# A change to a kernel

A Trainium2 kernel in raw Bass. Each change is traced through the code before it is run; then its result is given, and at the end why.

## The inputs

The reference program's inputs, by name, type and shape:

~~~text
x: float32 [2, 192, 64, 64]
L0_conv_w_qkv: float32 [576, 192]
L0_conv_b_qkv: float32 [576]
L0_conv_w_dw: float32 [576, 1, 3, 3]
L0_conv_b_dw: float32 [576]
L0_conv_w_proj: float32 [192, 192]
L0_conv_b_proj: float32 [192]
L0_conv_temperature: float32 [4, 1, 1]
L1_conv_ln_w: float32 [192]
L1_conv_ln_b: float32 [192]
L1_conv_Wq: float32 [192, 192]
L1_conv_Wk: float32 [192, 192]
L1_conv_Wv: float32 [192, 192]
L1_conv_w1: float32 [1]
L1_conv_w2: float32 [1]
~~~

## The kernel

This version passes the check below. Parts that the changes do not touch are left out, as marked.

~~~python
from contextlib import ExitStack
import concourse.bass as bass
from concourse import mybir
F32 = mybir.dt.float32
F16 = mybir.dt.float16
F32R = mybir.dt.float32r
ALU = mybir.AluOpType
ACT = mybir.ActivationFunctionType
AX_X = mybir.AxisListType.X
B, C, HH, WW = 2, 192, 64, 64
N = HH * WW
HEADS, HD = 4, 48
CT, CP = 2, 96
P = 128
HALF = 64
KR = HALF + HD
CH = 512
NCH = N // CH
KT = N // P
NB = 1024
NBL = N // NB
# ... lines 22 to 28 stand in the diff
MOVES = 16 * (4 + 4 + 2 + 4)
TILES_PAIR = 3
# ... lines 31 to 41 stand in the diff
            return ctx.enter_context(nc.sbuf_tensor(name, shape, dt))
        def sem(name):
            return ctx.enter_context(nc.semaphore(name))
        NT = B * CT
        xin = sb("gn_x", [CP, NT, N])
# ... lines 47 to 58 left out
        vec = sem("gn_vec")
# ... lines 60 to 65 left out
        with nc.Block() as block:
# ... lines 67 to 77 left out
            def _(pool):
# ... lines 79 to 81 left out
                pool.tensor_tensor(y[:, :], var[:, :], half[:, :], ALU.pow).then_inc(powed, 1)
            @block.tensor
            def _(pe):
                pe.wait_ge(group_in, 16)
                for k, src in enumerate((mean, var)):
                    pe.wait_ge(asked, k + 1)
                    pe.matmul(ps[0:CP, k, 0:NT], group[:, :], src[:, :], start=True, stop=True).then_inc(summed, 1)
            @block.vector
            def _(dve):
                n = [0]
                def link(ins):
                    n[0] += 1
                    ins.then_inc(vec, 1)
                    dve.wait_ge(vec, n[0])
# ... lines 96 to 106 left out
                link(dve.tensor_tensor(dev[:, :], dev[:, :], dev[:, :], ALU.mult))
                dve.tensor_tensor(var[:, :], mv[:, :, 1], dev[:, :], ALU.add).then_inc(asked, 1)
                dve.wait_ge(summed, 2)
                dve.wait_ge(asked, 2)
                dve.tensor_scalar(var[:, :], ps[0:CP, 1, 0:NT], 1e-5, None, ALU.add).then_inc(pow_asked, 1)
                dve.wait_ge(powed, 2)
                dve.wait_ge(pow_asked, 1)
                link(dve.scalar_tensor_tensor(out=t[:, :], in0=var[:, :], scalar=-0.5, in1=y[:, :], op0=ALU.mult, op1=ALU.mult))
                link(dve.tensor_tensor(t[:, :], t[:, :], y[:, :], ALU.mult))
                link(dve.scalar_tensor_tensor(out=y[:, :], in0=t[:, :], scalar=1.5, in1=y[:, :], op0=ALU.add, op1=ALU.mult))
                for i in range(NT):
                    dve.tensor_scalar(xin[:, i, :], xin[:, i, :], mean[:, i:i + 1], y[:, i:i + 1],
                                      ALU.subtract, ALU.mult).then_inc(z_made, 1)
class Uses:
    def __init__(self, base):
        self.base, self.n = base, 0
    def next(self):
        self.n += 1
        return self.base + self.n - 1, (self.n - 1) % 2
def layer0(nc, z_dram, w_qkv, vecs, temperature, consts, ss_dram, rn_dram, o_dram):
    with ExitStack() as ctx:
        def sb(name, shape, dt=F32):
            return ctx.enter_context(nc.sbuf_tensor(name, shape, dt))
        def psum(name, shape):
            return ctx.enter_context(nc.psum_tensor(name, shape, F32))
        def sem(name):
            return ctx.enter_context(nc.semaphore(name))
        ZS = 4
        z = sb("z", [CP, ZS, CT, CH])
        w = sb("w", [CP, TILES_PAIR, CT, P])
        vec = sb("vec", [P, TILES_PAIR, TAPS + 2])
        pad = sb("pad", [KR, PW, PW])
# ... lines 139 to 144 stand in the diff
        mhalf = sb("mhalf", [P, 2, KT])
        u = sb("u", [KR, NB])
        hi = sb("hi", [KR, 2, NB], F16)
        lo = sb("lo", [KR, 2, NB], F16)
        q_a = sb("q_a", [P, 2, N], F16)
        k_a = sb("k_a", [P, 2, N], F16)
        q_b = sb("q_b", [P, 2, N // 2], F16)
        k_b = sb("k_b", [P, 2, N], F16)
        vt = sb("vt", [P, 2, KT, HALF])
        prob = sb("prob", [P, PR, NB])
        acc_s = sb("acc_s", [P, CH])
        rden = sb("rden", [P, CH])
        o_s = sb("o_s", [P, 2, CH])
        ident = sb("ident", [P, P])
        ones_blk = sb("ones_blk", [P, P])
# ... lines 160 to 166 stand in the diff
        z_in = [sem(f"z_in{i}") for i in range(ZS)]
        w_in = [sem(f"w_in{i}") for i in range(TILES_PAIR)]
        const_in = sem("const_in")
        help_full = sem("help_full")
        help_free = sem("help_free")
        conv_op = sem("conv_op")
        sq_done = sem("sq_done")
        ss_out = sem("ss_out")
# ... lines 175 to 177 left out
        norm_op = sem("norm_op")
# ... lines 179 to 183 left out
        cur_set = sem("cur_set")
        scores = sem("scores")
        exped = sem("exped")
        pv_done = sem("pv_done")
        acc_free = sem("acc_free")
        o_op = sem("o_op")
        o_out = sem("o_out")
        o_stored = sem("o_stored")
# ... lines 192 to 197 stand in the diff
            @block.sync
            def _(sp):
                sp.dma_start(ident[:, :], consts["ident"]).then_inc(const_in, 16)
                sp.dma_start(ones_blk[:, :], consts["ones_blk"]).then_inc(const_in, 16)
                sp.dma_start(den_sel[:, :], consts["den_sel"]).then_inc(const_in, 16)
                sp.dma_start(temp[:, :], temperature.partition_broadcast(P)).then_inc(const_in, 16)
                def load_w(slot, tile):
                    sp.dma_start(w[:, slot, :, :].rearrange("p c (h o) -> p c h o", h=2)[:, :, :, 0:HD],
                                 w_qkv[tile]).then_inc(w_in[slot], 16)
                    for h in range(2):
                        sp.dma_start(vec[h * HALF:h * HALF + HD, slot, :], vecs[tile, h]).then_inc(w_in[slot], 16)
                def load_z(chunks, tile, batch, taken):
                    for c in chunks:
                        if taken is not None:
                            sp.wait_ge(help_full, taken + c % ZS)
                        sp.dma_start(z[:, c % ZS, :, :],
                                     z_dram[batch, :, c * CH:(c + 1) * CH].rearrange("(t p) n -> p t n", p=CP)
                                     ).then_inc(z_in[c % ZS], 16)
                def store_block(g, j):
                    sp.wait_ge(o_op, NBL * g + j + 2)
                    for h in range(2):
                        sp.dma_start(o_dram[g, :, j * NB + h * CH:j * NB + (h + 1) * CH],
                                     o_s[h * HALF:h * HALF + HD, j % 2, :]).then_inc(o_out, 16)
                    sp.wait_ge(o_out, 32 * (NBL * g + j + 1))
# ... lines 222 to 233 stand in the diff
                        sp.dma_start(sq[h * HALF:h * HALF + HD, :],
                                     rn_dram[h:h + 1, :].partition_broadcast(HD)).then_inc(rn_in, 16)
                def split_out(slot, k, scores_needed):
                    if scores_needed is not None:
                        sp.wait_ge(scores, scores_needed)
                    for c in range(4):
# ... lines 240 to 242 left out
                        for dst, src in ((q_a[0:HD], hi[0:HD]), (q_a[HD:2 * HD], hi[0:HD]), (k_a[0:HD], hi[HALF:KR]),
                                         (k_a[2 * HD:P], hi[HALF:HALF + REST])):
                            sp.dma_start(dst[:, slot, cols], src[:, c % 2, :]).then_inc(split_in[c % 2], 16)
                        for r in range(4):
                            sp.dma_start(k_b[r * REST:r * REST + TAIL, slot, cols], hi[HALF + REST:KR, c % 2, :]).then_inc(split_in[c % 2], 16)
                        sp.wait_ge(lo_done, 4 * k + c + 1)
                        for dst, src in ((k_a[HD:2 * HD], lo[HALF:KR]), (q_a[2 * HD:P], lo[0:REST])):
                            sp.dma_start(dst[:, slot, cols], src[:, c % 2, :]).then_inc(split_in[c % 2], 16)
# ... lines 251 to 254 left out
                sp.wait_ge(zero_set, 1)
                for t in range(TILES_PAIR):
                    load_w(t, t)
# ... lines 258 to 266 stand in the diff
                    if not last:
# ... lines 268 to 279 stand in the diff
                    base, g = base + USE_EVEN, g + 1
# ... lines 281 to 297 stand in the diff
                with sp.Fori(0, PAIRS - 1) as i:
                    pair(i, False)
                pair(PAIRS - 1, True)
            @block.gpsimd
            def _(pool):
# ... lines 303 to 308 stand in the diff
                pool.memset(vt[:, :, :, HD:HD + 1], 1.0).then_inc(vt_set, 1)
                def prepare(k, convs):
                    pool.wait_ge(conv_op, CONV_OPS * convs)
                    for c in range(4):
                        cols = slice(c * NB, (c + 1) * NB)
                        pool.tensor_tensor(sq[:, cols], qk[:, cols], qk[:, cols], ALU.mult).then_inc(sq_done, 1)
                    pool.wait_ge(norm_asked, k + 1)
                    pool.tensor_tensor(nry[:, :, :], nrm[:, :, :], mhalf[:, :, :], ALU.pow).then_inc(powed, 1)
                    for c in range(4):
# ... lines 318 to 323 stand in the diff
                    if not last:
                        prepare(2 * i + 2, 3 * i + 4)
                with pool.Fori(0, PAIRS - 1) as i:
# ... lines 327 to 329 left out
            def _(act):
                def head(slot, g):
                    act.wait_ge(cur_set, g + 1)
                    for a in range(STEPS):
                        act.wait_ge(scores, 2 * (STEPS * g + a) + 2)
# ... lines 335 to 341 stand in the diff
                    head(1, 2 * i + 1)
                    head(0, 2 * i + 2)
                head(1, 2 * PAIRS - 1)
            @block.tensor
            def _(pe):
                def project(slot, tile, c, use):
                    n, bank = use
                    helper_free(n)
                    pe.wait_ge(z_in[c % ZS], 16 * (2 * tile + c // ZS + 1))
                    for t in range(CT):
                        ins = pe.matmul(ps_h[0:KR, bank, :], w[:, slot, t, 0:KR], z[:, c % ZS, t, :],
                                        start=(t == 0), stop=(t == CT - 1))
                    ins.then_inc(help_full, 1)
# ... lines 355 to 366 stand in the diff
                    for m4 in range(4):
                        m = q * 4 + m4
                        ins = pe.transpose(ps_h[:, bank, m4 * P:m4 * P + KR], vv[:, m * P:(m + 1) * P], ident[0:KR, 0:KR])
                    ins.then_inc(help_full, 1)
                def denominators(g, j, use):
                    n, bank = use
                    helper_free(n)
                    pe.wait_ge(acc_free, NBL * g + j + 3)
                    pe.matmul(ps_h[:, bank, :], den_sel[:, :], acc_s[:, :], start=True, stop=True).then_inc(help_full, 1)
                uses = Uses(0)
                pe.wait_ge(const_in, 16 * NCONST)
# ... lines 378 to 385 stand in the diff
                pe.wait_ge(conv_op, CONV_OPS * 2)
                for q in range(8):
                    transpose_v(q, uses.next())
                def score(slot, g, a):
# ... lines 390 to 392 left out
                    for n in (a, a + 1):
                        j, m = n // KT, n % KT
                        pe.wait_ge(exped, STEPS * g + n + 1)
# ... lines 396 to 405 left out
                def head(slot, g, base, prep, last=False):
                    uses = Uses(base)
                    def weigh(a):
                        j, m = a // KT, a % KT
                        pe.wait_ge(exped, STEPS * g + a + 3)
                        if m == 0:
                            pe.wait_ge(acc_free, NBL * g + j + 1)
                        for h in range(2):
                            ins = pe.matmul(ps_a[h * HALF:(h + 1) * HALF, j % 2, :], vt[:, slot, m, :],
                                            prob[:, a % PR, h * CH:(h + 1) * CH], start=(m == 0), stop=(m == KT - 1))
                        ins.then_inc(pv_done, 1)
                    for a in range(0, STEPS, 2):
                        if a + 2 < STEPS:
                            score(slot, g, a + 2)
                        elif not last:
                            score(1 - slot, g + 1, 0)
                        if a == 0:
                            pe.wait_ge(help_free, base - 1)
                        weigh(a)
                        weigh(a + 1)
                        for n in (a, a + 1):
                            j, m = n // KT, n % KT
                            prep(j, m, uses)
                            if j >= 1 and m == DEN_AT[j]:
                                denominators(g, j - 1, uses.next())
                    denominators(g, NBL - 1, uses.next())
                def even(i):
                    def prep(j, m, uses):
                        if j == 0 and m in range(3, 19, 2):
# ... lines 435 to 444 stand in the diff
                        if last:
                            return
                        if j == 0 and m in range(3, 19, 2):
# ... lines 448 to 455 stand in the diff
                            project(1, 3 * i + 4, m - 22, uses.next())
                        if j == 3 and m in range(16, 32, 2):
                            if m == 16:
                                pe.wait_ge(conv_op, CONV_OPS * (3 * i + 5))
                            transpose_v((m - 16) // 2, uses.next())
                    head(1, 2 * i + 1, USE_FIRST + i * USE_PAIR + USE_EVEN, prep, last)
                pe.wait_ge(help_free, USE_FIRST)
# ... lines 463 to 469 left out
            def _(dve):
                def full(n):
                    dve.wait_ge(help_full, n + 1)
                def evac_project(slot, c, use):
                    n, bank = use
                    full(n)
# ... lines 476 to 520 stand in the diff
                        elif not (isinstance(k, int) and k == 0):
                            dve.wait_ge(lo_done, 4 * k)
                        for h in range(2):
                            r = slice(h * HALF, h * HALF + HD)
                            ins = dve.tensor_tensor(u[r, :], qk[r, cols], sq[r, cols], ALU.mult)
                        ins.then_inc(unit_op, 1)
                        dve.wait_ge(unit_op, 8 * k + 2 * c + 1)
                        if c >= 2 or not (isinstance(k, int) and k == 0):
                            dve.wait_ge(split_in[c % 2], MOVES * (2 * k + c // 2))
                        dve.tensor_copy(hi[:, c % 2, :], u[:, :]).then_inc(unit_op, 1)
                def evac_vt(slot, q, use):
                    n, bank = use
                    full(n)
                    dve.tensor_copy(vt[:, slot, q * 4:(q + 1) * 4, 0:HD],
                                    ps_h[:, bank, :].rearrange("p (m d) -> p m d", d=P)[:, :, slot * HALF:slot * HALF + HD]
                                    ).then_inc(help_free, 1)
                def set_cur(slot, g):
# ... lines 538 to 545 stand in the diff
                    dve.tensor_copy(acc_s[:, :], ps_a[:, j % 2, :]).then_inc(acc_free, 1)
                def finish(g, j, use):
                    n, bank = use
                    full(n)
                    dve.reciprocal(rden[:, :], ps_h[:, bank, :]).then_inc(help_free, 1)
                    dve.wait_ge(help_free, n + 1)
                    dve.wait_ge(o_stored, NBL * g + j + 1)
                    dve.tensor_tensor(o_s[:, j % 2, :], acc_s[:, :], rden[:, :], ALU.mult).then_inc(o_op, 1)
                dve.sem_inc(acc_free, 2)
                dve.sem_inc(o_op, 1)
                dve.wait_ge(const_in, 16 * NCONST)
                dve.tensor_scalar(tabs[:, :], temp[:, :], -1.0, None, ALU.mult).then_inc(vstep, 1)
# ... lines 558 to 584 stand in the diff
                def even(i):
                    uses = Uses(USE_FIRST + i * USE_PAIR)
                    g = 2 * i
                    set_cur(1, g + 1)
                    dve.wait_ge(w_in[2], 48 * (i + 1))
                    for c in range(8):
                        evac_project(2, c, uses.next())
# ... lines 592 to 602 stand in the diff
                    dve.wait_ge(pv_done, STEPS * g + 1)
                    for q in range(8):
                        evac_vt(1, q, uses.next())
                    copy_acc(g, 3)
                    finish(g, 3, uses.next())
                def odd(i, last):
                    uses = Uses(USE_FIRST + i * USE_PAIR + USE_EVEN)
                    g = 2 * i + 1
                    if not last:
                        set_cur(0, g + 1)
                        dve.wait_ge(w_in[0], 48 * (i + 2))
                        for c in range(8):
                            evac_project(0, c, uses.next())
                        conv(0, qk, 3 * i + 3, uses.base + uses.n)
# ... lines 617 to 634 stand in the diff
                        dve.wait_ge(pv_done, STEPS * g + 1)
                        for q in range(8):
                            evac_vt(0, q, uses.next())
                    copy_acc(g, 3)
                    finish(g, 3, uses.next())
# ... lines 640 to 644 left out
def layer1(nc, x, o_dram, weights, consts, m_dram, r_dram, res_dram, q_dram, out):
    with ExitStack() as ctx:
        def sb(name, shape, dt=F32, scope=None):
            return (scope or ctx).enter_context(nc.sbuf_tensor(name, shape, dt))
        def psum(name, shape):
            return ctx.enter_context(nc.psum_tensor(name, shape, F32))
        def sem(name):
            return ctx.enter_context(nc.semaphore(name))
        QB = 1024
        NQ = N // QB
# ... lines 655 to 663 left out
        gp = sb("gp", [P, CT, N])
        g = gp[0:CP, :, :]
        prob = [gp[:, s, :] for s in range(2)]
        vb = sb("vb", [P, N])
        rn = sb("rn", [P, N])
# ... lines 669 to 692 left out
        sums = sb("sums", [P, 2, NQ])
# ... lines 694 to 699 left out
        with ExitStack() as first:
            xg = sb("xg", [CP, CT, N], F32, first)
            o_buf = sb("o_buf", [CP, 4, CT, CH], F32, first)
            x_buf = sb("x_buf", [CP, 4, CT, CH], F32, first)
            sq_buf = sb("sq_buf", [CP, 2, CT, CH], F32, first)
        kst = sb("kst", [P, RT, N], F32R)
# ... lines 706 to 749 left out
        exped = sem("exped1")
# ... lines 751 to 771 left out
        with nc.Block() as block:
            @block.sync
            def _(sp):
                for dst, src in ((wp, weights["wp"]), (wq, weights["wq"]), (wk, weights["wk"]), (wv, weights["wv"])):
                    sp.dma_start(dst[:, :, :], src).then_inc(const_in, 16)
# ... lines 777 to 782 left out
                def image(b):
                    if b:
                        sp.wait_ge(w_done, 4 + NG * RB * b)
                    for c in range(NCH):
# ... lines 787 to 790 left out
                        for buf, src in ((o_buf, o_dram[b]), (x_buf, x[b])):
                            sp.dma_start(buf[:, s, :, :],
                                         src[:, cols].rearrange("(t p) n -> p t n", p=CP)).then_inc(chunk_in[s], 16)
# ... lines 794 to 815 left out
                    def store_q(c):
# ... lines 817 to 819 left out
                        for part in range(2):
                            for copy in range(2):
                                r0 = (2 * part + copy) * C
                                sp.dma_start(q_dram[r0:r0 + C, cols].rearrange("(t p) n -> p t n", p=CP),
# ... lines 824 to 831 left out
                    def load_q(row, s):
                        sp.wait_ge(s_full, b * USE + PRO + NQ * (row - 1))
                        sp.dma_start(qs[:, s, :, :].bitcast(F32), q_dram[:, bass.ds(row * P, P)].rearrange("(t p) n -> p t n", p=P)
                                     ).then_inc(qs_in[s], 16)
                    def load_res(row, s):
                        sp.wait_ge(ot_stored, RB * b + row + 1)
                        sp.dma_start(res[:, s, :, :], res_dram[b, :, bass.ds(row * P, P)].rearrange("(t p) n -> p t n", p=CP)
                                     ).then_inc(res_in[s], 16)
                    def store(row, s, at=2):
                        sp.wait_ge(t_free, TR + turn(b, row + 1, at) + 1)
                        sp.dma_start(out[b, :, bass.ds(row * P, P)].rearrange("(t p) n -> p t n", p=CP),
# ... lines 843 to 863 left out
                for b in range(B):
                    image(b)
            @block.gpsimd
            def _(pool):
# ... lines 868 to 870 left out
                pool.tensor_tensor(mix[:, 6:7], mix[:, 5:6], mhalf[:, 0:1], ALU.pow).then_inc(powed, 1)
                for b in range(B):
                    pool.wait_ge(pow_asked, 2 * b + 2)
                    pool.tensor_tensor(gst[:, 3, :], gst[:, 2, :], mhalf[0:CP, 0:CT], ALU.pow).then_inc(powed, 1)
                    pool.wait_ge(g_made, CT * b + CT)
                    for c in range(NCH):
                        cols = slice(c * CH, (c + 1) * CH)
                        pool.tensor_tensor(xg[:, :, cols], xg[:, :, cols], g[:, :, cols], ALU.add).then_inc(xg_made, 1)
                    pool.wait_ge(pow_asked, 2 * b + 3)
                    pool.tensor_tensor(ty[:, :], tv[:, :], mhalf[:, :], ALU.pow).then_inc(powed, 1)
# ... lines 881 to 885 left out
            def _(act):
                act.wait_ge(const_in, 16 * NCONST)
                act.activation(mix[:, 0:2], mixw[:, :], ACT.Exp).then_inc(mix_exp, 1)
                for b in range(B):
# ... lines 890 to 915 left out
                    def relu(row, s, c, first=False):
                        cols = slice(c * QB, (c + 1) * QB)
                        act.wait_ge(mx_op, MX * (RB * b + row) + 2 * c + 1)
                        if not first:
# ... lines 920 to 925 left out
                    def exp_piece(row, s, c, at=None):
# ... lines 927 to 929 left out
                        act.activation(prob[s][:, c * QB:(c + 1) * QB], ps_s[:, c % 2, :], ACT.Exp,
                                       bias=nbias[:, s, c:c + 1], scale=mix[:, 6:7],
                                       accum_out=sums[:, s, c:c + 1]).then_inc(exped, 1)
                    def factors(row, s):
                        act.wait_ge(mx_op, MX * (RB * b + row) + MX)
                        act.activation(fac[:, s, :], nbias[:, s, :], ACT.Exp,
                                       bias=nbmin[:, s:s + 1], scale=-1.0).then_inc(fac_made, 1)
# ... lines 937 to 940 left out
                    def slot(t, s, q, new, old, last):
# ... lines 942 to 984 left out
            def _(pe):
# ... lines 986 to 992 left out
                for b in range(B):
# ... lines 994 to 998 left out
                    if b:
                        pe.wait_ge(exped, NQ * RB * b)
# ... lines 1001 to 1010 left out
                    for j, src in enumerate((0, 2)):
                        pe.wait_ge(stat, (STAT + NCH) * b + NCH + (2 if j == 0 else 6))
                        pe.matmul(ps_o[0:CP, j * 8:j * 8 + CT], group[:, :], gst[:, src, :], start=True, stop=True).then_inc(f_full, 1)
# ... lines 1014 to 1041 left out
                    def score_half(row, s, j, u, first=False):
# ... lines 1043 to 1045 left out
                        if h == 0:
                            if first and c < 2:
                                pe.wait_ge(s_free, b * PRO + 2 + PRO)
                            else:
                                pe.wait_ge(exped, NQ * (RB * b + row) + c - 1)
# ... lines 1051 to 1106 left out
            def _(dve):
# ... lines 1108 to 1117 left out
                mix_step(dve.tensor_tensor(mix[:, 2:3], mix[:, 0:1], mix[:, 1:2], ALU.add))
                mix_step(dve.reciprocal(mix[:, 3:4], mix[:, 2:3]))
                mix_step(dve.tensor_scalar(mix[:, 4:6], mix[:, 0:2], mix[:, 3:4], None, ALU.mult))
# ... lines 1121 to 1123 left out
                mix_step(dve.scalar_tensor_tensor(out=mtmp[:, 0:1], in0=mix[:, 5:6], scalar=-0.5, in1=mix[:, 6:7], op0=ALU.mult, op1=ALU.mult))
                mix_step(dve.tensor_tensor(mtmp[:, 1:2], mtmp[:, 0:1], mix[:, 6:7], ALU.mult))
                mix_step(dve.scalar_tensor_tensor(out=mix[:, 6:7], in0=mtmp[:, 1:2], scalar=1.5, in1=mix[:, 6:7], op0=ALU.add, op1=ALU.mult))
                mix_step(dve.tensor_tensor(mix[:, 7:8], mix[:, 5:6], mix[:, 6:7], ALU.mult))
                dve.wait_ge(f_full, 1)
                dve.tensor_scalar(wqk[:, :, :], ps_o[0:CP, 0:CT * C].rearrange("p (t c) -> p t c", t=CT), mix[0:CP, 7:8], None,
                                  ALU.mult).then_inc(wqk_set, 1)
                for b in range(B):
# ... lines 1132 to 1141 left out
                    for c in range(NCH):
# ... lines 1143 to 1145 left out
                        for t in range(CT):
                            ins = dve.scalar_tensor_tensor(out=xg[:, t, cols], in0=ps_s[0:CP, i, t * CH:(t + 1) * CH],
                                                           scalar=pvec[:, t, 0:1], in1=x_buf[:, s, t, :],
                                                           op0=ALU.add, op1=ALU.add)
# ... lines 1150 to 1161 left out
                    stat_step(dve.tensor_tensor(gst[:, 1, :], gst[:, 1, :], gst[:, 1, :], ALU.mult))
                    stat_step(dve.tensor_tensor(gst[:, 2, :], gst[:, 1, :], mv[:, :, 1], ALU.add))
                    dve.wait_ge(f_full, 1 + FUSE * b + 2)
                    dve.tensor_scalar(gst[:, 2, :], ps_o[0:CP, 8:8 + CT], 1e-5, None, ALU.add).then_inc(pow_asked, 1)
                    dve.wait_ge(pow_asked, 2 * b + 2)
                    dve.wait_ge(powed, 2 * b + 3)
                    stat_step(dve.scalar_tensor_tensor(out=gst[:, 4, :], in0=gst[:, 2, :], scalar=-0.5, in1=gst[:, 3, :],
                                                       op0=ALU.mult, op1=ALU.mult))
                    stat_step(dve.tensor_tensor(gst[:, 4, :], gst[:, 4, :], gst[:, 3, :], ALU.mult))
                    dve.scalar_tensor_tensor(out=gst[:, 3, :], in0=gst[:, 4, :], scalar=1.5, in1=gst[:, 3, :],
                                             op0=ALU.add, op1=ALU.mult).then_inc(g_ready, 1)
                    dve.wait_ge(g_ready, b + 1)
                    for t in range(CT):
                        dve.tensor_scalar(g[:, t, :], xg[:, t, :], gst[:, 0, t:t + 1], gst[:, 3, t:t + 1],
                                          ALU.subtract, ALU.mult).then_inc(g_made, 1)
# ... lines 1177 to 1192 left out
                    dve.tensor_scalar(tv[:, :], tv[:, :], 1e-5, None, ALU.add).then_inc(pow_asked, 1)
                    dve.wait_ge(pow_asked, 2 * b + 3)
                    dve.wait_ge(powed, 2 * b + 4)
                    dve.scalar_tensor_tensor(out=tt[:, :], in0=tv[:, :], scalar=-0.5, in1=ty[:, :],
                                             op0=ALU.mult, op1=ALU.mult).then_inc(tok, 1)
                    dve.wait_ge(tok, TOK * b + 1)
                    dve.tensor_tensor(tt[:, :], tt[:, :], ty[:, :], ALU.mult).then_inc(tok, 1)
                    dve.wait_ge(tok, TOK * b + 2)
                    dve.scalar_tensor_tensor(out=ty[:, :], in0=tt[:, :], scalar=1.5, in1=ty[:, :],
                                             op0=ALU.add, op1=ALU.mult).then_inc(tok, 2)
# ... lines 1203 to 1214 left out
                    for c in range(NCH):
                        cols = slice(c * CH, (c + 1) * CH)
                        for t in range(CT):
                            dve.scalar_tensor_tensor(out=g[:, t, cols], in0=g[:, t, cols], scalar=pvec[:, t, 1:2],
                                                     in1=rn[0:CP, cols], op0=ALU.mult, op1=ALU.mult).then_inc(ln_op, 1)
                        for t in range(CT):
                            dve.wait_ge(ln_op, LN * b + 4 * c + 1 + t)
                            dve.tensor_scalar(g[:, t, cols], g[:, t, cols], pvec[:, t, 2:3], None, ALU.add).then_inc(ln_op, 1)
# ... lines 1223 to 1225 left out
                    def maximum(row, s, c):
# ... lines 1227 to 1230 left out
                        dve.tensor_scalar(nbias[:, s, c:c + 1], nmx[:, c:c + 1], mix[:, 6:7], None, ALU.mult).then_inc(mx_op, 1)
# ... lines 1232 to 1234 left out
                    def coefficients(row, s):
                        at = CO * (RB * b + row)
                        dve.wait_ge(fac_made, RB * b + row + 1)
                        dve.tensor_tensor(part[:, :], fac[:, s, :], sums[:, s, :], ALU.mult).then_inc(c_op, 1)
                        dve.wait_ge(c_op, at + 1)
                        dve.tensor_reduce(total[:, :], part[:, :], AX_X, ALU.add).then_inc(c_op, 1)
                        dve.wait_ge(c_op, at + 2)
                        dve.reciprocal(total[:, :], total[:, :]).then_inc(c_op, 1)
                        dve.wait_ge(c_op, at + 3)
                        dve.tensor_scalar(coef[:, s, :], fac[:, s, :], total[:, 0:1], mix[:, 4:5], ALU.mult, ALU.mult).then_inc(c_op, 1)
                        dve.wait_ge(c_op, at + 4)
                    def combine(row, s, c):
                        cols = slice(c * QB, (c + 1) * QB)
                        dve.wait_ge(squared, NQ * (RB * b + row) + c + 1)
                        dve.scalar_tensor_tensor(out=prob[s][:, cols], in0=prob[s][:, cols], scalar=coef[:, s, c:c + 1],
                                                 in1=sqr[s][:, cols], op0=ALU.mult, op1=ALU.add).then_inc(p_made, 1)
# ... lines 1251 to 1254 left out
                    def copy_output(row):
# ... lines 1256 to 1258 left out
                        dve.tensor_tensor(ob[:, :], ps_o[:, 0:C], ob_lo[:, :], ALU.add).then_inc(ob_made, 1)
                    def add_output(row, s, j, at):
# ... lines 1261 to 1263 left out
                        dve.tensor_tensor(ot[:, s, :, :], ps_t[0:CP, turn_bank(at), 0:CT * P].rearrange("p (t n) -> p t n", t=CT),
                                          res[:, s, :, :], ALU.add).then_inc(t_free, 1)
# ... lines 1266 to 1312 left out
def build(nc, a, out):
    consts = {k: a[k] for k in ("group", "mean", "ident", "ones_blk", "den_sel")}
    z_dram = nc.dram_tensor("z_scratch", [B, C, N], F32, kind="Internal").ap()
    ss_dram = nc.dram_tensor("ss_scratch", [2, N], F32, kind="Internal").ap()
    rn_dram = nc.dram_tensor("rn_scratch", [2, N], F32, kind="Internal").ap()
    o_dram = nc.dram_tensor("o_scratch", [B * HEADS, HD, N], F32, kind="Internal").ap()
    m_dram = nc.dram_tensor("m_scratch", [1, N], F32, kind="Internal").ap()
    r_dram = nc.dram_tensor("r_scratch", [1, N], F32, kind="Internal").ap()
    res_dram = nc.dram_tensor("res_scratch", [B, C, N], F32, kind="Internal").ap()
    q_dram = nc.dram_tensor("q_scratch", [4 * C, N], F32, kind="Internal").ap()
    group_norm_and_store(nc, a["x"], consts, z_dram)
    layer0(nc, z_dram, a["w_qkv"], a["vecs"], a["temperature"], consts, ss_dram, rn_dram, o_dram)
    o_by_image = o_dram.rearrange("(b h) d n -> b (h d) n", b=B)
    layer1(nc, a["x"], o_by_image, {k: a[k] for k in ("wp", "wq", "wk", "wv", "pvec", "mix")}, consts, m_dram, r_dram,
           res_dram, q_dram, out)
def kernel(x, L0_conv_w_qkv, L0_conv_b_qkv, L0_conv_w_dw, L0_conv_b_dw, L0_conv_w_proj, L0_conv_b_proj,
# ... lines 1329 to 1344 left out
    temperature = np.asarray(L0_conv_temperature).reshape(1, HEADS)
# ... lines 1346 to 1348 left out
    block_of = np.where(rows % HALF < HD, rows // HALF, -1)
    inputs = {
        "x": np.asarray(x).reshape(B, C, N),
# ... lines 1352 to 1376 left out
~~~

## The check

Each version is built for the chip and then run in the instruction-level simulator with its race detector on. The run must end, and the outputs must be finite and agree with the reference within bounds. A version can fail by a data race, a semaphore race, a deadlock, NaN or inf, wrong values, a read of memory that it has not written, or a refusal by the build. The simulator fills memory that was never written with NaN and refuses most reads of bytes that still belong to an earlier tile.

## Change 1, to the kernel above

~~~diff
--- before.py
+++ after.py
@@ -22,7 +22,8 @@
 ROWS = CH // WW
 TAPS = 9
 PW = WW + 2
-SPLIT = 4096.0
+SPLIT = 256.0
+ROOT = 16.0
 SAFE = 60.0
 REST = P - 2 * HD
 TAIL = HD - REST
@@ -31,11 +32,12 @@
 PR = 4
 PAIRS = B * HEADS // 2
 CONV_OPS = 2 * TAPS
-USE_FIRST = 8 + 8 + 8 + 8
-USE_EVEN = 8 + 8 + 8 + 4
-USE_ODD = 8 + 8 + 8 + 8 + 4
+SUM_M = 32
+USE_FIRST = 8 + 2 + 8 + 8
+USE_EVEN = 8 + 2 + 8 + 4
+USE_ODD = 8 + 2 + 8 + 8 + 4
 USE_PAIR = USE_EVEN + USE_ODD
-DEN_AT = {1: 12, 2: 4, 3: 4}
+DEN_AT = {1: 16, 2: 8, 3: 12}
 def group_norm_and_store(nc, x, consts, z_dram):
     with ExitStack() as ctx:
         def sb(name, shape, dt=F32):
@@ -139,6 +141,7 @@
         qk = sb("qk", [KR, N])
         vv = sb("vv", [KR, N])
         sq = sb("sq", [KR, N])
+        ss = sb("ss", [P, 2, CH])
         nrm = sb("nrm", [P, 2, KT])
         nry = sb("nry", [P, 2, KT])
         nrt = sb("nrt", [P, 2, KT])
@@ -160,7 +163,11 @@
         den_sel = sb("den_sel", [P, P])
         temp = sb("temp", [P, B * HEADS])
         tabs = sb("tabs", [P, B * HEADS])
-        cur = sb("cur", [P, 2, 2])
+        half_t = sb("half_t", [P, B * HEADS])
+        root = sb("root", [P, B * HEADS])
+        alpha = sb("alpha", [P, B * HEADS, 2])
+        cura = sb("cura", [P, 2])
+        cur = sb("cur", [P, 2])
         ps_s = psum("ps_s", [P, 2, NB])
         ps_a = psum("ps_a", [P, 2, CH])
         ps_h = psum("ps_h", [P, 2, CH])
@@ -192,6 +199,8 @@
         zero_set = sem("zero_set")
         vt_set = sem("vt_set")
         vstep = sem("vstep")
+        root_asked = sem("root_asked")
+        rooted = sem("rooted")
         STEPS = NBL * KT
         NCONST = 4
         with nc.Block() as block:
@@ -222,12 +231,14 @@
                     sp.sem_inc(o_stored, 1)
                 def sums_out(free_needed, k):
                     sp.wait_ge(help_free, free_needed)
-                    for h in range(2):
-                        sp.dma_start(ss_dram[h:h + 1, :], sq[h * HALF:h * HALF + 1, :]).then_inc(ss_out, 16)
-                    sp.wait_ge(ss_out, 32 * k + 32)
+                    for q in range(2):
+                        for h in range(2):
+                            sp.dma_start(ss_dram[h:h + 1, q * N // 2:(q + 1) * N // 2].rearrange("o (c n) -> (o c) n", c=4),
+                                         ss[h * (SUM_M - 1)::SUM_M, q, :]).then_inc(ss_out, 16)
+                    sp.wait_ge(ss_out, 64 * k + 64)
                     sp.dma_start(nrm[:, :, :], ss_dram.rearrange("h (p t) -> p h t", p=P)).then_inc(ss_in, 16)
                 def norms_out(k):
-                    sp.wait_ge(norm_op, 4 * k + 4)
+                    sp.wait_ge(norm_op, 5 * k + 5)
                     sp.dma_start(rn_dram.rearrange("h (p t) -> p h t", p=P), nry[:, :, :]).then_inc(rn_out, 16)
                     sp.wait_ge(rn_out, 16 * k + 16)
                     for h in range(2):
@@ -258,9 +269,10 @@
                 load_z(range(4), 0, 0, None)
                 load_z(range(4, 8), 0, 0, 1)
                 load_z(range(4), 1, 0, 5)
-                sums_out(16, 0)
-                load_z(range(4, 8), 1, 0, 17)
+                sums_out(10, 0)
+                load_z(range(4, 8), 1, 0, 11)
                 norms_out(0)
+                load_z(range(4), 2, 0, 15)
                 split_out(0, 0, None)
                 def pair(i, last):
                     base, g = USE_FIRST + i * USE_PAIR, 2 * i
@@ -268,12 +280,14 @@
                         sp.wait_ge(conv_op, CONV_OPS * (3 * i + 2))
                         for t in range(2):
                             load_w(t, 3 * i + 3 + t)
-                    load_z(range(4), 3 * i + 2, i // 2, base - 11)
                     load_z(range(4, 8), 3 * i + 2, i // 2, base + 1)
+                    if not last:
+                        nxt = (i + 1) // 2
+                        load_z(range(4), 3 * i + 3, nxt, base + 5)
                     store_block(g, 0)
-                    sums_out(base + 17, g + 1)
+                    sums_out(base + 11, g + 1)
+                    norms_out(g + 1)
                     store_block(g, 1)
-                    norms_out(g + 1)
                     split_out(1, g + 1, 2 * STEPS * g + 1)
                     store_block(g, 2)
                     store_block(g, 3)
@@ -281,17 +295,16 @@
                     if not last:
                         sp.wait_ge(conv_op, CONV_OPS * (3 * i + 3))
                         load_w(2, 3 * i + 5)
-                        nxt = (i + 1) // 2
-                        load_z(range(4), 3 * i + 3, nxt, base)
                         load_z(range(4, 8), 3 * i + 3, nxt, base + 1)
                         load_z(range(4), 3 * i + 4, nxt, base + 5)
                     store_block(g, 0)
                     if not last:
-                        sums_out(base + 17, g + 1)
-                        load_z(range(4, 8), 3 * i + 4, nxt, base + 18)
+                        sums_out(base + 11, g + 1)
+                        load_z(range(4, 8), 3 * i + 4, nxt, base + 12)
+                        norms_out(g + 1)
                     store_block(g, 1)
                     if not last:
-                        norms_out(g + 1)
+                        load_z(range(4), 3 * i + 5, nxt, base + 16)
                         split_out(0, g + 1, 2 * STEPS * g + 1)
                     store_block(g, 2)
                     store_block(g, 3)
@@ -303,6 +316,7 @@
                 pool.memset(w[:, :, :, :], 0.0)
                 pool.memset(vec[:, :, :], 0.0).then_inc(zero_set, 1)
                 pool.memset(pad[:, :, :], 0.0).then_inc(zero_set, 1)
+                pool.memset(half_t[:, :], 0.5)
                 pool.memset(mhalf[:, :, :], -0.5).then_inc(zero_set, 1)
                 pool.memset(vt[:, :, :, HD:HALF], 0.0).then_inc(vt_set, 1)
                 pool.wait_ge(vt_set, 1)
@@ -318,6 +332,8 @@
                         pool.wait_ge(unit_op, 8 * k + 2 * c + 2)
                         pool.tensor_tensor(lo[:, c % 2, :], u[:, :], hi[:, c % 2, :], ALU.subtract).then_inc(lo_done, 1)
                 pool.wait_ge(zero_set, 3)
+                pool.wait_ge(root_asked, 1)
+                pool.tensor_tensor(root[:, :], root[:, :], half_t[:, :], ALU.pow).then_inc(rooted, 1)
                 prepare(0, 1)
                 def pair(i, last):
                     prepare(2 * i + 1, 3 * i + 3)
@@ -335,7 +351,7 @@
                         if a >= PR or not isinstance(g, int) or g > 0:
                             act.wait_ge(pv_done, STEPS * g + a - PR + 1)
                         act.activation(prob[:, a % PR, :], ps_s[:, a % 2, :], ACT.Exp,
-                                       bias=cur[:, slot, 1:2], scale=cur[:, slot, 0:1]).then_inc(exped, 1)
+                                       bias=cur[:, slot:slot + 1], scale=1.0 / SPLIT).then_inc(exped, 1)
                 act.sem_inc(exped, 2)
                 head(0, 0)
                 with act.Fori(0, PAIRS - 1) as i:
@@ -355,12 +371,14 @@
                 def helper_free(n):
                     if not isinstance(n, int) or n >= 2:
                         pe.wait_ge(help_free, n - 1)
-                def sums(c, k, use):
+                def sums(q, k, use):
                     n, bank = use
                     helper_free(n)
-                    pe.wait_ge(sq_done, 4 * k + c // 2 + 1)
-                    pe.matmul(ps_h[0:KR, bank, :], ones_blk[0:KR, 0:KR], sq[:, c * CH:(c + 1) * CH],
-                              start=True, stop=True).then_inc(help_full, 1)
+                    pe.wait_ge(sq_done, 4 * k + 2 * q + 2)
+                    for c in range(4):
+                        ins = pe.matmul(ps_h[c * SUM_M:(c + 1) * SUM_M, bank, :], ones_blk[0:KR, HALF - SUM_M + 1:HALF + 1],
+                                        sq[:, (4 * q + c) * CH:(4 * q + c + 1) * CH], start=True, stop=True)
+                    ins.then_inc(help_full, 1)
                 def transpose_v(q, use):
                     n, bank = use
                     helper_free(n)
@@ -378,8 +396,8 @@
                 pe.wait_ge(w_in[0], 48)
                 for c in range(8):
                     project(0, 0, c, uses.next())
-                for c in range(8):
-                    sums(c, 0, uses.next())
+                for q in range(2):
+                    sums(q, 0, uses.next())
                 pe.wait_ge(w_in[1], 48)
                 for c in range(8):
                     project(1, 1, c, uses.next())
@@ -435,10 +453,10 @@
                             if m == 3:
                                 pe.wait_ge(w_in[2], 48 * (i + 1))
                             project(2, 3 * i + 2, (m - 3) // 2, uses.next())
-                        if j == 1 and m in range(14, 30, 2):
-                            sums((m - 14) // 2, 2 * i + 1, uses.next())
-                        if j == 3 and m in range(8, 24, 2):
-                            transpose_v((m - 8) // 2, uses.next())
+                        if j == 1 and m in (18, 22):
+                            sums((m - 18) // 4, 2 * i + 1, uses.next())
+                        if j == 3 and m in range(16, 32, 2):
+                            transpose_v((m - 16) // 2, uses.next())
                     head(0, 2 * i, USE_FIRST + i * USE_PAIR, prep)
                 def odd(i, last):
                     def prep(j, m, uses):
@@ -448,8 +466,8 @@
                             if m == 3:
                                 pe.wait_ge(w_in[0], 48 * (i + 2))
                             project(0, 3 * i + 3, (m - 3) // 2, uses.next())
-                        if j == 1 and m in range(14, 22):
-                            sums(m - 14, 2 * i + 2, uses.next())
+                        if j == 1 and m in (18, 20):
+                            sums((m - 18) // 2, 2 * i + 2, uses.next())
                         if j == 1 and m in range(22, 30):
                             if m == 22:
                                 pe.wait_ge(w_in[1], 48 * (i + 2))
@@ -476,45 +494,48 @@
                     rows = slice(1 + c * ROWS, 1 + (c + 1) * ROWS)
                     dve.tensor_scalar(pad[:, rows, 1:WW + 1], ps_h[0:KR, bank, :].rearrange("p (r c) -> p r c", c=WW),
                                       vec[0:KR, slot, 0:1], None, ALU.add).then_inc(help_free, 1)
-                def conv(slot, dst, tiles, n_free):
+                def conv(slot, dst, tiles, n_free, first=0, end=CONV_OPS):
                     dve.wait_ge(help_free, n_free)
-                    for tap in range(TAPS):
+                    for op in range(first, end):
+                        tap, h = op // 2, op % 2
                         dy, dx = tap // 3, tap % 3
-                        for h in range(2):
-                            r0 = h * (HH // 2)
-                            src = pad[:, r0 + dy:r0 + dy + HH // 2, dx:dx + WW]
-                            out = dst[:, h * N // 2:(h + 1) * N // 2].rearrange("p (r c) -> p r c", c=WW)
-                            if tap == 0:
-                                ins = dve.tensor_scalar(out, src, vec[0:KR, slot, 1:2], vec[0:KR, slot, 10:11],
-                                                        ALU.mult, ALU.add)
-                            else:
-                                dve.wait_ge(conv_op, CONV_OPS * tiles + 2 * tap + h - 1)
-                                ins = dve.scalar_tensor_tensor(out=out, in0=src, scalar=vec[0:KR, slot, 1 + tap:2 + tap],
-                                                               in1=out, op0=ALU.mult, op1=ALU.add)
-                            ins.then_inc(conv_op, 1)
-                def evac_sums(c, use):
+                        r0 = h * (HH // 2)
+                        src = pad[:, r0 + dy:r0 + dy + HH // 2, dx:dx + WW]
+                        out = dst[:, h * N // 2:(h + 1) * N // 2].rearrange("p (r c) -> p r c", c=WW)
+                        if tap == 0:
+                            ins = dve.tensor_scalar(out, src, vec[0:KR, slot, 1:2], vec[0:KR, slot, 10:11],
+                                                    ALU.mult, ALU.add)
+                        else:
+                            dve.wait_ge(conv_op, CONV_OPS * tiles + op - 1)
+                            ins = dve.scalar_tensor_tensor(out=out, in0=src, scalar=vec[0:KR, slot, 1 + tap:2 + tap],
+                                                           in1=out, op0=ALU.mult, op1=ALU.add)
+                        ins.then_inc(conv_op, 1)
+                def evac_sums(q, use):
                     n, bank = use
                     full(n)
-                    dve.tensor_copy(sq[:, c * CH:(c + 1) * CH], ps_h[0:KR, bank, :]).then_inc(help_free, 1)
-                def norms(k):
+                    dve.tensor_copy(ss[:, q, :], ps_h[:, bank, :]).then_inc(help_free, 1)
+                def norms_ask(k):
                     dve.wait_ge(ss_in, 16 * k + 16)
                     if not (isinstance(k, int) and k == 0):
                         dve.wait_ge(rn_out, 16 * k)
                     dve.tensor_scalar(nrm[:, :, :], nrm[:, :, :], 1e-24, None, ALU.max).then_inc(norm_asked, 1)
+                def norms(k):
                     dve.wait_ge(norm_asked, k + 1)
                     dve.wait_ge(powed, k + 1)
+                    dve.tensor_copy(cura[:, :], alpha[:, bass.ds(k, 1), :].rearrange("p o h -> p (o h)"))
                     dve.scalar_tensor_tensor(out=nrt[:, :, :], in0=nrm[:, :, :], scalar=-0.5, in1=nry[:, :, :],
                                              op0=ALU.mult, op1=ALU.mult).then_inc(norm_op, 1)
-                    dve.wait_ge(norm_op, 4 * k + 1)
+                    dve.wait_ge(norm_op, 5 * k + 1)
                     dve.tensor_tensor(nrt[:, :, :], nrt[:, :, :], nry[:, :, :], ALU.mult).then_inc(norm_op, 1)
-                    dve.wait_ge(norm_op, 4 * k + 2)
+                    dve.wait_ge(norm_op, 5 * k + 2)
                     dve.scalar_tensor_tensor(out=nry[:, :, :], in0=nrt[:, :, :], scalar=1.5, in1=nry[:, :, :],
                                              op0=ALU.add, op1=ALU.mult).then_inc(norm_op, 1)
-                    dve.wait_ge(norm_op, 4 * k + 3)
-                    dve.tensor_scalar(nry[:, :, :], nry[:, :, :], SPLIT, None, ALU.mult).then_inc(norm_op, 1)
-                def split(k):
+                    dve.wait_ge(norm_op, 5 * k + 3)
+                    for h in range(2):
+                        dve.tensor_scalar(nry[:, h, :], nry[:, h, :], cura[:, h:h + 1], None, ALU.mult).then_inc(norm_op, 1)
+                def split(k, chunks=range(4)):
                     dve.wait_ge(rn_in, 32 * k + 32)
-                    for c in range(4):
+                    for c in chunks:
                         cols = slice(c * NB, (c + 1) * NB)
                         if c >= 1:
                             dve.wait_ge(lo_done, 4 * k + c)
@@ -538,8 +559,7 @@
                     dve.wait_ge(vstep, 4)
                     if not (isinstance(g, int) and g == 0):
                         dve.wait_ge(exped, STEPS * (g - 1) + 3)
-                    dve.tensor_copy(cur[:, slot, 0:1], temp[:, bass.ds(g, 1)])
-                    dve.tensor_copy(cur[:, slot, 1:2], tabs[:, bass.ds(g, 1)]).then_inc(cur_set, 1)
+                    dve.tensor_copy(cur[:, slot:slot + 1], tabs[:, bass.ds(g, 1)]).then_inc(cur_set, 1)
                 def copy_acc(g, j):
                     dve.wait_ge(pv_done, STEPS * g + KT * (j + 1))
                     dve.wait_ge(o_op, NBL * g + j + 1)
@@ -558,27 +578,43 @@
                 dve.wait_ge(vstep, 1)
                 dve.tensor_tensor(tabs[:, :], tabs[:, :], temp[:, :], ALU.max).then_inc(vstep, 1)
                 dve.wait_ge(vstep, 2)
+                dve.tensor_scalar(root[:, :], tabs[:, :], 1e-30, None, ALU.max).then_inc(root_asked, 1)
                 dve.tensor_scalar(tabs[:, :], tabs[:, :], -1.0, SAFE, ALU.mult, ALU.add).then_inc(vstep, 1)
                 dve.wait_ge(vstep, 3)
-                dve.tensor_scalar(tabs[:, :], tabs[:, :], 0.0, None, ALU.min)
-                dve.tensor_scalar(temp[:, :], temp[:, :], 1.0 / (SPLIT * SPLIT), None, ALU.mult).then_inc(vstep, 1)
+                dve.tensor_scalar(tabs[:, :], tabs[:, :], 0.0, None, ALU.min).then_inc(vstep, 1)
                 set_cur(0, 0)
                 dve.memset(u[:, :], 0.0).then_inc(vstep, 1)
                 dve.wait_ge(vstep, 5)
+                dve.wait_ge(rooted, 1)
+                dve.tensor_scalar(alpha[:, :, 1], root[:, :], ROOT, None, ALU.mult)
+                dve.reciprocal(root[:, :], root[:, :]).then_inc(vstep, 1)
+                dve.wait_ge(vstep, 6)
+                dve.scalar_tensor_tensor(out=alpha[:, :, 0], in0=temp[:, :], scalar=SPLIT / ROOT, in1=root[:, :],
+                                         op0=ALU.mult, op1=ALU.mult).then_inc(vstep, 1)
+                dve.wait_ge(vstep, 7)
                 dve.wait_ge(zero_set, 2)
                 uses = Uses(0)
                 dve.wait_ge(w_in[0], 48)
                 for c in range(8):
                     evac_project(0, c, uses.next())
                 conv(0, qk, 0, 8)
-                for c in range(8):
-                    evac_sums(c, uses.next())
+                for q in range(2):
+                    evac_sums(q, uses.next())
                 dve.wait_ge(w_in[1], 48)
                 for c in range(8):
                     evac_project(1, c, uses.next())
+                norms_ask(0)
+                conv(1, vv, 1, 18, 0, 4)
                 norms(0)
-                conv(1, vv, 1, 24)
-                split(0)
+                conv(1, vv, 1, 18, 4, 8)
+                split(0, (0,))
+                conv(1, vv, 1, 18, 8, 11)
+                split(0, (1,))
+                conv(1, vv, 1, 18, 11, 14)
+                split(0, (2,))
+                conv(1, vv, 1, 18, 14, 17)
+                split(0, (3,))
+                conv(1, vv, 1, 18, 17, CONV_OPS)
                 dve.wait_ge(vt_set, 2)
                 for q in range(8):
                     evac_vt(0, q, uses.next())
@@ -592,11 +628,12 @@
                     conv(2, qk, 3 * i + 2, uses.base + uses.n)
                     copy_acc(g, 0)
                     finish(g, 0, uses.next())
-                    for c in range(8):
-                        evac_sums(c, uses.next())
+                    for q in range(2):
+                        evac_sums(q, uses.next())
+                    norms_ask(g + 1)
+                    norms(g + 1)
                     copy_acc(g, 1)
                     finish(g, 1, uses.next())
-                    norms(g + 1)
                     split(g + 1)
                     copy_acc(g, 2)
                     finish(g, 2, uses.next())
@@ -617,18 +654,27 @@
                     copy_acc(g, 0)
                     finish(g, 0, uses.next())
                     if not last:
-                        for c in range(8):
-                            evac_sums(c, uses.next())
+                        for q in range(2):
+                            evac_sums(q, uses.next())
                         dve.wait_ge(w_in[1], 48 * (i + 2))
                         for c in range(8):
                             evac_project(1, c, uses.next())
+                            if c == 4:
+                                norms_ask(g + 1)
                         v_uses = uses.base + uses.n
+                        norms(g + 1)
                     copy_acc(g, 1)
                     finish(g, 1, uses.next())
                     if not last:
-                        norms(g + 1)
-                        conv(1, vv, 3 * i + 4, v_uses)
-                        split(g + 1)
+                        conv(1, vv, 3 * i + 4, v_uses, 0, 4)
+                        split(g + 1, (0,))
+                        conv(1, vv, 3 * i + 4, v_uses, 4, 7)
+                        split(g + 1, (1,))
+                        conv(1, vv, 3 * i + 4, v_uses, 7, 10)
+                        split(g + 1, (2,))
+                        conv(1, vv, 3 * i + 4, v_uses, 10, 13)
+                        split(g + 1, (3,))
+                        conv(1, vv, 3 * i + 4, v_uses, 13, CONV_OPS)
                     copy_acc(g, 2)
                     finish(g, 2, uses.next())
                     if not last:
~~~

### Trace

1. Hunks in order.
- Constants: SPLIT 4096 to 256, new ROOT and SUM_M; USE_FIRST/EVEN/ODD become 26/22/30; DEN_AT moves.
- SBUF: new `ss`, `half_t`, `root`, `alpha`, `cura`; `cur` becomes [P, 2]. Semaphores `root_asked`, `rooted`.
- SP: `sums_out` does four DMAs from `ss`; `norms_out` waits 5k+5; `load_z` calls move earlier.
- Pool: `half_t` memset, root pow. ACT: immediate scale. PE: `sums(q)` packs four matmuls in one bank of `ps_h`.
- DVE: `conv` takes a range; `evac_sums` goes to `ss`; `norms_ask`/`norms` split; alpha set-up; `split` by chunk.

2. Space. Added: `ss` 4096 B plus about 130 B. The visible layer0 tensors total about 203,600 B per partition (z 16384, pad 17424, qk/vv/sq 49152, q_a/k_a/k_b 49152, q_b 8192, vt and prob 32768, the rest smaller). Usable is about 212,992, so roughly 9 KB remains.

3. Use numbering, prologue. PE: project 0..7, sums 8..9, project 10..17, transposes 18..25: 26 uses. DVE evacuates in the same order, and `conv(1, vv, 1, 18, ...)` waits for use 17's evacuation. All bases (26, +22, +30) are even, so banks agree with `(self.n - 1) % 2`.

4. Even head. PE: project at j=0 gives 0..7; den 0 at j=1, m=16 is 8; sums at m=18, 22 are 9, 10; den 1 at j=2, m=8 is 11; den 2 at j=3, m=12 is 12; transposes from m=16 are 13..20; den 3 is 21. Total 22. DVE: project, finish 0, sums, finish 1, finish 2, vt, finish 3. The orders match, and `sums_out(base + 11, ...)` covers use 10.

5. Odd head. 0..7 project, 8 den 0, 9..10 sums, 11..18 project(1), 19 den 1, 20 den 2, 21..28 transposes, 29 den 3. Total 30. DVE's `v_uses` = base+19 follows use 18. In the last head only the four denominators remain on both sides.

6. z slots. `load_z(range(4), 2, 0, 15)`: slot c was last read by use 14+c, full at 15+c. `load_z(range(4, 8), 1, 0, 11)`: use 10+c, full at 11+c. In the loop, base+1, base+5, base+12 (project(1) chunk 0 is use 11) and base+16 (chunk 4 is use 15) all fit. The first half of tile 3i+5 is loaded in pair i with batch `nxt`, and tile 2's in the prologue; each slot still gets two loads per tile, so `z_in` counts hold.

7. Sums matmul. `ones_blk[0:KR, 33:65]` has 32 columns: 33 is a head-0 column and 64 a head-1 column, given `rows % HALF < HD`. Each output is 32 partitions at 0/32/64/96. Four `start=True` in one bank: does one clear another? The Trainium skill's PSUM page limits the clearing to bank × quadrants written, and no group accumulates further. Start 96 is a listed column-tile position. `sq_done` 4k+2q+2 covers both 1024-column chunks of q.

8. Reading `ss`: h=0 takes 0, 32, 64, 96; h=1 takes 31, 63, 95, 127. The DRAM side is [4, 512] at q·2048, matching chunk 4q+c. Four DMAs × 16 = 64. Partitions step in dim 0 only, the dim the DGE takes the partition from. `evac_sums` for k+1 follows DVE's `ss_in` wait for k, which follows `ss_out`. The rn DMA overwrites `sq` only after `help_free` shows PE done.

9. Norms. Increments: three, then two, five per k; waits 5k+1, 5k+2, 5k+3 and 5k+5 agree. `cura` is copied without an increment, but the next op's increment follows it on the FIFO engine and is waited before the scalar read. Its previous reader is finished through `norm_out` → `rn_in`, waited in `split`. `alpha[:, bass.ds(k, 1), :]` reaches k=7 of 8.

10. Set-up. `vstep` runs 1,2,3,4 (min), 5 (u), 6 (reciprocal), 7 (alpha 0). Pool reads `root` after `root_asked` 1; `half_t` is covered by `zero_set` 3 from the later memset. DVE waits `rooted` 1. No cycle: Pool needs only its own memsets and `root_asked`.

11. Is the `tabs` rewrite after the `root` op a race? `root` reads `tabs`; the next DVE op writes `tabs` with no wait. Likewise `alpha[:, :, 1]` reads `root` just before the in-place reciprocal. These are write-after-read on one strict-FIFO engine. The measured hazard in the Vector pages is read-after-write; the next op starts after the pipe drains, so its writes come after the earlier reads. Whether the detector demands a wait here is not shown; `copy_acc` does wait on `o_op` for such a pair, which leaves some doubt.

12. Values. q carries temp·16/root, k carries 16·root (root = sqrt of |temp|); the product is 256·temp, undone by `scale=1.0 / SPLIT`. An inexact pow cancels. `lo` is about 2^-11 of a value up to 16·sqrt|temp|; fp16 steps near 6e-8 are ample. The 1e-30 floor keeps the reciprocal finite.

13. Split and conv interleaving. `conv` waits 18·tiles+op-1, as before; ranges 0-4-8-11-14-17-18 and 0-4-7-10-13-18 cover every op once. `split` chunk 2 waits `split_in`; SP reaches `split_out(0, 0, None)` once help_full is 18, already reached. `unit_op` keeps 8 per k.

14. Progress in the loop. Even: PE j=3, m=0 needs `copy_acc(g, 1)`; DVE first needs `ss_in` and `powed`, which need SP's `sums_out` after `store_block(g, 0)`, already satisfied by finish 0. SP's moved `norms_out` waits on DVE's `norms`, now before finish 1. Odd: `norms_ask` at c=4 needs `ss_in`, issued before the load of chunks 4..7. `store_block(g, 1)` follows finish 1, which precedes `split`. No cycle.

15. Weighing. Counts, slots and order all close. The riskiest new access is the unwaited overwrite of `tabs` and `root`; next is the output at partition 96. The forecast is a pass, with a race report or a build refusal as the remaining chances.

Verdict before the run: it passes the check (chance of passing: 72 in 100).

### Result

The version passed the check. It also gave the right result on a Trainium2 chip.

## Why change 1 passed

A near version produced NaN or inf:

~~~text
NonfiniteError: rden has 12288 nonfinite elements, 18.75%
~~~

From that version to this one:

~~~diff
--- before.py
+++ after.py
@@ -456,6 +456,6 @@
                         if j == 1 and m in (18, 22):
                             sums((m - 18) // 4, 2 * i + 1, uses.next())
-                        if j == 3 and m in range(8, 24, 2):
-                            transpose_v((m - 8) // 2, uses.next())
+                        if j == 3 and m in range(16, 32, 2):
+                            transpose_v((m - 16) // 2, uses.next())
                     head(0, 2 * i, USE_FIRST + i * USE_PAIR, prep)
                 def odd(i, last):
~~~

The near version broke the helper numbering in the even head. PE and DVE each draw numbers from their own `Uses`, and `full(n)` checks only a count, so both must take helpers in the same order; the code sets this rule. DVE runs `finish(g, 2, ...)` before `evac_vt(1, q, ...)`. `DEN_AT` places that denominator at j=3, m=12, so `m in range(16, 32, 2)` keeps the transposes behind it: denominator base+12, transposes base+13 to base+20.

With `range(8, 24, 2)`, transposes at m=8, 10, 12 take base+12, 13, 14 (`prep` runs before `denominators`), and the denominator gets base+15. `finish` then inverts a bank of transposed v.

The message names `rden`, and its count fits. Each 128-column block holds 16 zero columns from the padding rows of `vv`: 64 × 128 = 8192 elements. Another 16 per block are not written by the transpose and keep base+10's sums, likely zero on half the partitions (padding columns of `ones_blk`, whose contents are left out): 64 × 64 = 4096. Together 12288 of 65536, 18.75%. The split is computed, not run.

The trace in hindsight. The forecast was right. Step 4 decided it: it recounted den 2 as use 12 and the transposes as 13..20, and matched them to DVE's order. Step 11's "the next op starts after the pipe drains" is false as a general claim: the Trainium skill's VectorE page says a next op that is not held starts earlier. The measured hazard there is read-after-write, and these pairs are write-after-read. Step 9's `norm_out` names no semaphore in the printed code: `norm_op` counts to 5k+5 and lets SP's `norms_out` run. The pass settles step 11's doubt about the detector, and the chip gave the right result. Step 7 assumed the contents of `ones_blk`, whose making is left out. Step 15 named the unwaited overwrites as the riskiest access, while the near version broke at step 4's order.

To carry over. When a change retimes work that shares numbered helper banks under one running count, list each head's uses in order on the producing and consuming engines, and require the same sequence of kinds, since equal totals and bank parity do not show a swap.
